# A change to a kernel

A Trainium2 kernel in Tile for eight cores. Each change is traced through the code before it is run; then its result is given, and at the end why.

## The inputs

The reference program's inputs, by name, type and shape, before any split over the cores:

~~~text
x: bfloat16 [16, 128, 512]
ctx_512: bfloat16 [16, 128, 128]
L0_ffn_gate_weight: bfloat16 [32, 512]
L0_ffn_e_bias: bfloat16 [32]
L0_ffn_w1: bfloat16 [32, 256, 512]
L0_ffn_w2: bfloat16 [32, 512, 256]
L0_ffn_w3: bfloat16 [32, 256, 512]
L0_ffn_shared_w1: bfloat16 [256, 512]
L0_ffn_shared_w2: bfloat16 [512, 256]
L0_ffn_shared_w3: bfloat16 [256, 512]
~~~

## The kernel

This version passes the check below. Parts that the changes do not touch are left out, as marked.

~~~python
import concourse.bass as bass
from concourse import mybir
FH = mybir.dt.float16
BF = mybir.dt.bfloat16
F32 = mybir.dt.float32
I32 = mybir.dt.int32
ALU = mybir.AluOpType
ACT = mybir.ActivationFunctionType
AX = mybir.AxisListType
CORES = ("core_a", "core_b", "hbm")
GROUPS = [list(range(8))]
D = 512
NE = 4
NT = 4
NF = 5
NS = NT * 128
NTOK = 2048
NPAD = NTOK + 128 * NF
EPS = 1e-5
def input_shard_spec():
    return {
        "x": (CORES, None, None),
        "ctx_512": (CORES, None, None),
        "L0_ffn_w1": (CORES, None, None),
        "L0_ffn_w2": (CORES, None, None),
        "L0_ffn_w3": (CORES, None, None),
    }
def kernel(tc, ins, outs):
# ... lines 29 to 31 left out
    xg = nc.dram_tensor("xg", [NPAD, D], BF)
    part = nc.dram_tensor("part", [NPAD, D], BF)
# ... lines 34 to 38 left out
    ):
        def ps_s(shape, name, dt=F32):
            return ps.tile(shape, dt, name=name, tag="s", bufs=2)
        def ps_tp(shape, name, dt=BF):
            return ps.tile(shape, dt, name=name, tag="tp", bufs=2)
        def ps_av(shape, name, dt=F32):
            return ps.tile(shape, dt, name=name, tag="av", bufs=2)
        xs = cst.tile([128, 2, D], BF, name="xs")
        cx = cst.tile([128, 2, 128], BF, name="cx")
# ... lines 48 to 50 left out
        gwn = cst.tile([32, D], BF, name="gwn")
        nc.scalar.dma_start(out=gwn[:], in_=ins["L0_ffn_gate_weight"][:, :])
        ebb = cst.tile([128, 32], BF, name="ebb")
        nc.scalar.dma_start(out=ebb[:], in_=ins["L0_ffn_e_bias"][:].unsqueeze(0).to_broadcast([128, 32]))
        NW = NE + 1
        natw = wts.tile([128, 3 * NW, 1024], BF, name="natw")
# ... lines 57 to 67 left out
        ident = cst.tile([128, 128], BF, name="ident")
        nc.vector.memset(ident[:], 1.0)
        nc.gpsimd.affine_select(ident[:], ident[:], pattern=[[-1, 128]], compare_op=ALU.is_equal, fill=0.0, base=0, channel_multiplier=1)
        mhalf = cst.tile([128, 2], F32, name="mhalf")
        nc.gpsimd.memset(mhalf[:], -0.5)
        cm = cst.tile([128, 2, 2, 8, 2, 2, 16], BF, name="cm")
        vx = cst.tile([128, 2, 8, 17], BF, name="vx")
        nc.vector.memzero(cm[:, 0])
        nc.vector.memzero(cm[:, 1])
        nc.vector.memset(vx[:, :, :, 16:17], 1.0)
        def copy_keys(b):
            for j in range(2):
                nc.gpsimd.tensor_copy(cm[:, b, j, :, :, j, :], cx[:, b, :].rearrange("p (k d) -> p k d", k=8).unsqueeze(2).to_broadcast([128, 8, 2, 16]))
        h1 = cst.tile([128, 2, D], F32, name="h1")
        q = cst.tile([128, 2, D], BF, name="q")
        qT = cst.tile([128, 2, 4, 128], BF, name="qT")
        kbd = cst.tile([128, 2, 4, 2, 128], BF, name="kbd")
        def stats(src, tag):
            st = wk.tile([128, 6], F32, name=tag + "st")
            nc.vector.bn_stats(st[:], src)
            mv = wk.tile([128, 2], F32, name=tag + "mv")
            nc.vector.bn_aggr(mv[:], st[:])
            ve = wk.tile([128, 1], F32, name=tag + "ve")
            nc.vector.tensor_scalar(out=ve[:], in0=mv[:, 1:2], scalar1=EPS, scalar2=None, op0=ALU.add)
            r = wk.tile([128, 1], F32, name=tag + "r")
            nc.gpsimd.tensor_tensor(r[:], ve[:], mhalf[:, 0:1], ALU.pow)
            return mv, r
        wT = wts.tile([128, NW, 3, 1024], BF, name="wT")
        w1T = [wT[:, e, 0].rearrange("p (c i) -> p c i", c=4) for e in range(NW)]
        w3T = [wT[:, e, 1].rearrange("p (c i) -> p c i", c=4) for e in range(NW)]
        w2T = [wT[:, e, 2].rearrange("p (k d) -> p k d", k=2) for e in range(NW)]
        def w_unit(e, i, eng):
            tile, cols = (ps_tp([128, 1024], "wtp"), 0) if eng == "v" else (ps_s([128, 1024], "wts", BF), 0)
            tp = tile[:]
# ... lines 102 to 111 left out
        wunits = [(e, i) for e in [NE, 0, 1, 2, 3] for i in range(3)]
        def scores(b, cc, gp):
            sp = ps_s([128, 2, 2, 2, 128], "sp")
            for c2 in range(2):
                for j in range(2):
                    for gi in range(2):
                        rows = slice(64 * gp + 32 * gi, 64 * gp + 32 * gi + 32)
                        nc.tensor.matmul(sp[:, gi, c2, j, :], lhsT=kbd[rows, b, 2 * cc + c2, j, :], rhs=qT[rows, b, 2 * cc + c2, :], start=True, stop=True)
            p = wk.tile([128, 2, 2, 2, 128], BF, name=f"pT{cc}{gp}")
            nc.scalar.activation(p[:], sp[:], ACT.Exp)
            return p
        def keysT(b):
            ktp = ps_tp([128, 4, 2, 128], "ktp")
            for c in range(4):
                for j in range(2):
                    nc.tensor.transpose(ktp[:, c, j, :], cm[:, b, j, 2 * c:2 * c + 2].rearrange("p k r j d -> p (k r j d)"), ident[:])
            nc.vector.tensor_copy(kbd[:, b, 0:2], ktp[:, 0:2])
            nc.scalar.activation(kbd[:, b, 2:4], ktp[:, 2:4], ACT.Copy)
        def queriesT(b):
            qtp = ps_tp([128, 4, 128], "qtp")
            for c in range(4):
                nc.tensor.transpose(qtp[:, c, :], q[:, b, 128 * c:128 * c + 128], ident[:])
            nc.vector.tensor_copy(qT[:, b], qtp[:])
        def make_q(b, mv, r):
            rq = wk.tile([128, 1], F32, name="rq")
            nc.vector.tensor_scalar(out=rq[:], in0=r[:], scalar1=0.25, scalar2=None, op0=ALU.mult)
            nc.vector.tensor_scalar(out=q[:, b, :], in0=xs[:, b, :], scalar1=mv[:, 0:1], scalar2=rq[:], op0=ALU.subtract, op1=ALU.mult)
        def normalise(b, pT, v=None, bs=None):
            if v is None:
                v, bs = vx[:, b], slice(b, b + 1)
            for hf in range(2):
                av = ps_av([128, 16, 17], "av")
                for hh in range(16):
                    h = 16 * hf + hh
                    c, g, j = h // 8, (h % 8) // 2, h % 2
                    nc.tensor.matmul(av[:, hh, :], lhsT=pT[c // 2][g // 2][:, g % 2, c % 2, j, :], rhs=v[:, h // 4, :], start=True, stop=True)
                rc = wk.tile([128, 16], F32, name="rc")
                nc.vector.reciprocal(rc[:], av[:, :, 16])
                at = wk.tile([128, 1, 256], F32, name="at")
                nc.vector.tensor_tensor(at[:, 0].rearrange("p (h d) -> p h d", d=16), av[:, :, 0:16], rc[:].unsqueeze(2).to_broadcast([128, 16, 16]), ALU.mult)
                cols = slice(256 * hf, 256 * hf + 256)
                nc.vector.tensor_tensor(h1[:, bs, cols], at[:], xs[:, bs, cols], ALU.add)
        ET = mybir.EngineType
        def take(n, eng):
            for _ in range(n):
                w_unit(*wunits.pop(0), eng)
        sel32 = cst.tile([128, 32], BF, name="sel32")
        eye2 = cst.tile([2, 2], F32, name="eye2")
        mx = cst.tile([128, 2], F32, name="mx")
        ksq = cst.tile([128, 2, 128], F32, name="ksq")
        qsq = [cst.tile([128, D], BF, name=f"qsq{b}") for b in range(2)]
        qn = cst.tile([128, 64], F32, name="qn")
        kn = cst.tile([128, 16], F32, name="kn")
        mxb = cst.tile([128, 2], BF, name="mxb")
        mr2 = cst.tile([2, 1], F32, name="mr2")
        mqs = cst.tile([1, 2], F32, name="mqs")
        safe = cst.tile([1, 1], F32, name="safe")
        unsafe = cst.tile([1, 1], I32, name="unsafe")
        zw = cst.tile([128, D], BF, name="zw")
        nc.vector.memset(zw[:], 0.0)
        def warm(n, dm):
            for _ in range(n):
                nc.tensor.matmul(dm[:], lhsT=zw[:, 0:128], rhs=zw[:], start=True, stop=True)
        with tc.manual_schedule(engines={ET.PE, ET.Activation, ET.DVE, ET.Pool}):
            dm = ps_av([128, D], "dm")
            warm(5, dm)
            copy_keys(0)
            s0 = stats(xs[:, 0, :], "l1")
            s1 = stats(xs[:, 1, :], "l1")
            copy_keys(1)
            for b in range(2):
                nc.gpsimd.tensor_copy(vx[:, b, :, 0:16], cx[:, b, :].rearrange("p (k d) -> p k d", k=8))
            keysT(0)
            warm(2, dm)
            make_q(0, *s0)
            queriesT(0)
            make_q(1, *s1)
            pA = {}
            pA[0, 0, 0] = scores(0, 0, 0)
            pA[0, 0, 1] = scores(0, 0, 1)
            keysT(1)
            queriesT(1)
            nc.gpsimd.tensor_tensor(ksq[:], cx[:], cx[:], ALU.mult)
            for b in range(2):
                nc.gpsimd.tensor_tensor(qsq[b][:], q[:, b], q[:, b], ALU.mult)
            nc.gpsimd.tensor_copy(eye2[:], ident[0:2, 0:2])
            pA[0, 1, 0] = scores(0, 1, 0)
            take(1, "v")
            nc.vector.tensor_reduce(kn[:], ksq[:].rearrange("p b (k d) -> p (b k) d", d=16), axis=AX.X, op=ALU.add)
            nc.vector.tensor_reduce(mx[:, 1:2], kn[:], axis=AX.X, op=ALU.max)
            pA[0, 1, 1] = scores(0, 1, 1)
            take(1, "v")
            gtp = ps_tp([128, 4, 32], "gtp")
            for c in range(4):
                nc.tensor.transpose(gtp[:, c, :], gwn[:, 128 * c:128 * c + 128], ident[0:32, 0:32])
            gwT = cst.tile([128, 4, 32], BF, name="gwT")
            nc.vector.tensor_copy(gwT[:], gtp[:])
            pA[1, 0, 0] = scores(1, 0, 0)
            take(1, "v")
            nc.vector.tensor_reduce(qn[:, 0:32], qsq[0][:].rearrange("p (h d) -> p h d", d=16), axis=AX.X, op=ALU.add)
            normalise(0, [[pA[0, c, g] for g in range(2)] for c in range(2)])
            pA[1, 0, 1] = scores(1, 0, 1)
            take(1, "v")
            nc.vector.tensor_reduce(qn[:, 32:64], qsq[1][:].rearrange("p (h d) -> p h d", d=16), axis=AX.X, op=ALU.add)
            nc.vector.tensor_reduce(mx[:, 0:1], qn[:], axis=AX.X, op=ALU.max)
            nc.vector.tensor_scalar(out=mxb[:], in0=mx[:], scalar1=1.02, scalar2=None, op0=ALU.mult)
            pA[1, 1, 0] = scores(1, 1, 0)
            take(1, "v")
            mp = ps_tp([2, 128], "mp")
            nc.tensor.transpose(mp[:], mxb[:], ident[:])
            nc.vector.tensor_reduce(mr2[:], mp[:], axis=AX.X, op=ALU.max)
            pA[1, 1, 1] = scores(1, 1, 1)
            take(1, "v")
            mq = ps_tp([1, 2], "mq", F32)
            nc.tensor.matmul(mq[:], lhsT=mr2[:], rhs=eye2[:], start=True, stop=True)
            nc.vector.tensor_copy(mqs[:], mq[:])
            nc.vector.tensor_scalar(out=safe[:], in0=mqs[:, 0:1], scalar1=mqs[:, 1:2], scalar2=3600.0, op0=ALU.mult, op1=ALU.is_le)
            nc.vector.tensor_scalar(out=unsafe[:], in0=safe[:], scalar1=-1.0, scalar2=1.0, op0=ALU.mult, op1=ALU.add)
            take(1, "v")
            with nc.allow_low_precision(reason="0/1 values"):
                nc.vector.tensor_reduce(sel32[:], ident[:].rearrange("p (g h) -> p h g", g=4), axis=AX.X, op=ALU.add)
            normalise(1, [[pA[1, c, g] for g in range(2)] for c in range(2)])
        slow = nc.values_load(unsafe[0:1, 0:1], min_val=0, max_val=1)
        with tc.If(slow > 0):
            with tc.For_i(0, 2, 1) as bi:
                qTf = wk.tile([128, 4, 128], BF, name="qTf", bufs=1)
                kf = wk.tile([128, 4, 2, 128], BF, name="kf", bufs=1)
                vf = wk.tile([128, 8, 17], BF, name="vf", bufs=1)
# ... lines 240 to 242 left out
                m = wk.tile([128, 4, 4, 2], F32, name="m")
                for g in range(4):
                    sp = ps_s([128, 4, 2, 128], "sp")
                    for c in range(4):
                        nc.tensor.matmul(sp[:, c], lhsT=qTf[32 * g:32 * g + 32, c, :], rhs=kf[32 * g:32 * g + 32, c].rearrange("p j t -> p (j t)"), start=True, stop=True)
                    nc.vector.tensor_reduce(m[:, :, g, :], sp[:], axis=AX.X, op=ALU.max)
                mn = wk.tile([128, 4, 32], BF, name="mn")
                nc.vector.tensor_scalar(out=mn[:], in0=m[:].rearrange("p c g j -> p (c g j)").unsqueeze(1).to_broadcast([128, 4, 32]), scalar1=-1.0, scalar2=None, op0=ALU.mult)
                mtp = ps_tp([128, 128], "mtp")
                nc.tensor.transpose(mtp[:], mn[:].rearrange("p a h -> p (a h)"), ident[:])
                mT = wk.tile([128, 128], BF, name="mT")
                nc.vector.tensor_copy(mT[:], mtp[:])
                pT = [[None, None], [None, None]]
                for cc in range(2):
                    for gp in range(2):
                        sp = ps_s([128, 2, 2, 2, 128], "sp")
                        for gi in range(2):
                            g = 2 * gp + gi
                            rows = slice(32 * g, 32 * g + 32)
                            for c2 in range(2):
                                c = 2 * cc + c2
                                for j in range(2):
                                    h = 8 * c + 2 * g + j
                                    nc.tensor.matmul(sp[:, gi, c2, j, :], lhsT=kf[rows, c, j, :], rhs=qTf[rows, c, :], start=True, stop=False)
                                    nc.tensor.matmul(sp[:, gi, c2, j, :], lhsT=sel32[rows, h:h + 1].to_broadcast([32, 128]), rhs=mT[rows, :], start=False, stop=True)
                        p = wk.tile([128, 2, 2, 2, 128], BF, name=f"pT{cc}{gp}")
                        nc.scalar.activation(p[:], sp[:], ACT.Exp)
                        pT[cc][gp] = p
                normalise(None, pT, vf, bass.ds(bi, 1))
        xrow = [cst.tile([128, D], BF, name=f"xrow{b}") for b in range(2)]
        xnT = cst.tile([128, 4, 2, 128], BF, name="xnT")
        identh = cst.tile([128, 128], FH, name="identh")
        nc.gpsimd.tensor_copy(identh[:], ident[:])
        cT = cst.tile([32, 2, 128], FH, name="cT")
        cme = cst.tile([128, 64], FH, name="cme")
        xgv = xg[0:NTOK, :].rearrange("(r b p) f -> r b p f", r=8, b=2)
        partv = part[0:NTOK, :].rearrange("(r b p) f -> r b p f", r=8, b=2)
        iota_i = cst.tile([128, NS], I32, name="iota_i")
        nc.gpsimd.iota(iota_i[:], pattern=[[1, NS]], base=1, channel_multiplier=0)
        iota1 = cst.tile([128, NS], FH, name="iota1")
        nc.gpsimd.tensor_copy(iota1[:], iota_i[:])
        dump_i = cst.tile([128, NF], I32, name="dump_i")
        nc.gpsimd.iota(dump_i[:], pattern=[[128, NF]], base=NTOK, channel_multiplier=1)
        dump = cst.tile([128, NF], F32, name="dump")
        nc.gpsimd.tensor_copy(dump[:], dump_i[:])
        tri = cst.tile([128, 2, 128], F32, name="tri")
# ... lines 289 to 292 left out
        emask = cst.tile([128, 4], F32, name="emask")
# ... lines 294 to 296 left out
        amask = cst.tile([128, 2], F32, name="amask")
        nc.gpsimd.tensor_tensor(amask[:], emask[:, 0:2], emask[:, 2:4], ALU.add)
        bc_i = cst.tile([128, 4], I32, name="bc_i")
        nc.gpsimd.iota(bc_i[:], pattern=[[-2048, 4]], base=-8192, channel_multiplier=64)
        bc_f = cst.tile([128, 4], F32, name="bc_f")
        nc.gpsimd.tensor_copy(bc_f[:], bc_i[:])
        basec = cst.tile([128, 4], FH, name="basec")
        nc.gpsimd.tensor_tensor(basec[:], bc_f[:], emask[:], ALU.mult)
        tc_i = cst.tile([128, 2], I32, name="tc_i")
        nc.gpsimd.iota(tc_i[:], pattern=[[-64, 2]], base=0, channel_multiplier=1)
        half2 = cst.tile([128, 2], F32, name="half2")
# ... lines 308 to 310 left out
        ones2 = cst.tile([128, 2], FH, name="ones2")
        nc.gpsimd.tensor_copy(ones2[:], half2[:])
        tc_f = cst.tile([128, 2], F32, name="tc_f")
        nc.gpsimd.tensor_copy(tc_f[:], tc_i[:])
        tcol2 = cst.tile([128, 2], FH, name="tcol2")
        nc.gpsimd.tensor_tensor(tcol2[:], tc_f[:], half2[:], ALU.mult)
        basea = cst.tile([128, 1], FH, name="basea")
        own = cst.tile([128, 4], F32, name="own")
        nc.gpsimd.tensor_tensor(own[:], basec[:], emask[:], ALU.mult)
        for e in range(1, 4):
            nc.gpsimd.tensor_tensor(own[:, 0:1], own[:, 0:1], own[:, e:e + 1], ALU.add)
        nc.gpsimd.tensor_copy(basea[:], own[:, 0:1])
        NK = 12
        ci = cst.tile([128, NK], I32, name="ci")
        nc.gpsimd.iota(ci[:], pattern=[[128, NK]], base=NS, channel_multiplier=0)
        thr = cst.tile([128, NK], F32, name="thr")
        nc.gpsimd.tensor_copy(thr[:], ci[:])
        ci2 = cst.tile([128, NF], I32, name="ci2")
        nc.gpsimd.iota(ci2[:], pattern=[[1, NF]], base=0, channel_multiplier=0)
        fio = cst.tile([128, NF], F32, name="fio")
        nc.gpsimd.tensor_copy(fio[:], ci2[:])
        zeros64 = cst.tile([128, 64], F32, name="zeros64")
        nc.gpsimd.memset(zeros64[:], 0.0)
        zrow = cst.tile([128, 2, D], BF, name="zrow")
# ... lines 335 to 337 left out
        for k in range(NF):
            rs = slice(NTOK + 128 * k, NTOK + 128 * k + 128)
            nc.sync.dma_start(out=part[rs, :], in_=zrow[:, 0, :])
            nc.sync.dma_start(out=xg[rs, :], in_=zrow[:, 0, :])
        with (
            tc.collective(replica_groups=GROUPS, shared_outs=[cme[:], xg[0:NTOK, :]], sems=3) as cc,
            tc.manual_schedule(engines={ET.PE, ET.Activation, ET.DVE}),
        ):
            sems = cc.sems
            incs = [None] * 3
            dm = ps_av([128, D], "dm")
            warm(8, dm)
            sB = [stats(h1[:, b, :], "l2") for b in range(2)]
            xns, xlos, xtps = [], [], []
            for b in range(2):
                mv, r = sB[b]
                xn = wk.tile([128, D], F32, name="xn")
                mr_ = wk.tile([128, 1], F32, name="mr_")
                nc.vector.tensor_scalar(out=mr_[:], in0=mv[:, 0:1], scalar1=r[:], scalar2=-1.0, op0=ALU.mult, op1=ALU.mult)
                nc.vector.tensor_scalar(out=xrow[b][:], in0=h1[:, b, :], scalar1=r[:], scalar2=mr_[:], op0=ALU.mult, op1=ALU.add)
                nc.scalar.activation(xn[:], h1[:, b, :], ACT.Identity, bias=mr_[:], scale=r[:])
                incs[b] = cc.remote_dma_broadcast_einops(xgv[:, b], xrow[b][:], remote_sem=sems[b], repeat="R p f -> S R p f")
                xtp = ps_tp([128, 2, 4, 128], "xtp")
                for c in range(4):
                    nc.tensor.transpose(xtp[:, 0, c, :], xrow[b][:, 128 * c:128 * c + 128], ident[:])
                xlo = wk.tile([128, D], BF, name="xlo")
                nc.vector.tensor_tensor(xlo[:], xn[:], xrow[b][:], ALU.subtract)
                xtps.append(xtp)
                xlos.append(xlo)
                warm(1, dm)
            lg = ps_av([128, 2, 32], "lg")
            for b in range(2):
                for c in range(4):
                    nc.tensor.transpose(xtps[b][:, 1, c, :], xlos[b][:, 128 * c:128 * c + 128], ident[:])
                xloT = wk.tile([128, 4, 128], BF, name="xloT")
                nc.vector.tensor_copy(xnT[:, :, b, :], xtps[b][:, 0])
                nc.scalar.activation(xloT[:], xtps[b][:, 1], ACT.Copy)
                warm(1, dm)
                for c in range(4):
                    nc.tensor.matmul(lg[:, b, :], lhsT=xnT[:, c, b, :], rhs=gwT[:, c, :], start=(c == 0), stop=False)
                for c in range(4):
                    nc.tensor.matmul(lg[:, b, :], lhsT=xloT[:, c, :], rhs=gwT[:, c, :], start=False, stop=(c == 3))
            G2 = [128, 2, 8]
            en = wk.tile([128, 2, 32], F32, name="en")
            nc.scalar.activation(en[:], lg[:], ACT.Exp, scale=-1.0)
            for _ in range(4):
                take(1, "a")
                warm(2, dm)
            nc.vector.tensor_scalar(out=en[:], in0=en[:], scalar1=1.0, scalar2=None, op0=ALU.add)
            sc = wk.tile([128, 2, 32], F32, name="sc")
            nc.vector.reciprocal(sc[:], en[:])
            sf = wk.tile([128, 2, 8, 4], F32, name="sf")
            nc.vector.tensor_tensor(sf[:].rearrange("p b g k -> p b (g k)"), sc[:], ebb[:].unsqueeze(1).to_broadcast([128, 2, 32]), ALU.add)
            hi = wk.tile([128, 2, 8, 2], F32, name="hi")
            lo = wk.tile([128, 2, 8, 2], F32, name="lo")
            nc.vector.tensor_tensor(hi[:], sf[:, :, :, 0:2], sf[:, :, :, 2:4], ALU.max)
            nc.vector.tensor_tensor(lo[:], sf[:, :, :, 0:2], sf[:, :, :, 2:4], ALU.min)
            t1 = wk.tile(G2, F32, name="t1")
            t2 = wk.tile(G2, F32, name="t2")
            t3 = wk.tile(G2, F32, name="t3")
# ... lines 398 to 401 left out
            gs = wk.tile(G2, F32, name="gs")
            nc.vector.tensor_tensor(gs[:], t1[:], t2[:], ALU.add)
            v8 = wk.tile(G2, F32, name="v8")
# ... lines 405 to 407 left out
            gr = wk.tile(G2, F32, name="gr")
            for b in range(2):
                nc.vector.match_replace(gr[:, b], v8[:, b], gs[:, b], -3.0e38)
            ms = wk.tile([128, 2, 8, 4], F32, name="ms")
            nc.vector.scalar_tensor_tensor(out=ms[:].rearrange("p b g k -> p (b g) k"), in0=gr[:].rearrange("p b g -> p (b g)").unsqueeze(2).to_broadcast([128, 16, 4]), scalar=-2.9e38, in1=sf[:].rearrange("p b g k -> p (b g) k"), op0=ALU.is_lt, op1=ALU.mult)
            v8b = wk.tile(G2, F32, name="v8b")
            mr = wk.tile([128, 2, 32], F32, name="mr")
            cw = wk.tile([128, 2, 32], F32, name="cw")
            sw = wk.tile([128, 2], F32, name="sw")
# ... lines 417 to 424 left out
            cwn = wk.tile([128, 2, 32], FH, name="cwn")
            nc.vector.tensor_tensor(cwn[:], cw[:], sw[:].unsqueeze(2).to_broadcast([128, 2, 32]), ALU.mult)
            ctp = ps_tp([32, 2, 128], "ctp", FH)
            for b in range(2):
                nc.tensor.transpose(ctp[:, b], cwn[:, b], identh[:])
            nc.vector.tensor_copy(cT[:], ctp[:])
            take(len(wunits), "a")
            warm(3, dm)
            incs[2] = cc.remote_dma_broadcast_einops(cme[:], cT[:].rearrange("e b t -> e (b t)"), remote_sem=sems[2], rearrange="R (S e) (g t) -> S (e R g) t", sizes={"e": 4, "g": 4})
            cc.wait_inc(sems[2], incs[2], acquire=[cme[:]])
            for b in range(2):
                cc.wait_inc(sems[b], incs[b], acquire=[xgv[:, b]])
        BC = lambda t, shape: t.to_broadcast(shape)
        mk = cst.tile([128, 64], F32, name="mk")
        cs = cst.tile([128, 64], F32, name="cs")
        mka = cst.tile([128, 2, 64], F32, name="mka")
        am = amask[:].unsqueeze(2).to_broadcast([128, 2, 64])
        off = cst.tile([128, 2], F32, name="off")
        oA = cst.tile([128, NS], FH, name="oA")
        oB = cst.tile([128, NS], FH, name="oB")
        vbd = cst.tile([128, 2, 64], FH, name="vbd")
        wbd = cst.tile([128, 2, 64], FH, name="wbd")
        bp2 = cst.tile([128, NT, 4], F32, name="bp2")
        idx = cst.tile([128, NT, NE], I32, name="idx")
        wv = cst.tile([128, NT, NE], F32, name="wv")
        nb = cst.tile([128, NE], F32, name="nb")
        ohs = [cst.tile([128, NS], FH, name=f"oh{pr}") for pr in range(2)]
        nc.gpsimd.tensor_tensor(wbd[:], cme[:].unsqueeze(1).to_broadcast([128, 2, 64]), am, ALU.mult)
        with tc.manual_schedule(engines={ET.PE, ET.Activation, ET.DVE}):
            nc.vector.tensor_scalar(out=mk[:], in0=cme[:], scalar1=0.0, scalar2=None, op0=ALU.is_gt)
            nc.vector.tensor_tensor_scan(cs[:], mk[:], zeros64[:], 0.0, ALU.add, ALU.add)
            nc.vector.tensor_tensor(mka[:], mk[:].unsqueeze(1).to_broadcast([128, 2, 64]), am, ALU.mult)
            offp = ps_tp([128, 2], "offp", F32)
            for i in range(2):
                nc.tensor.matmul(offp[:, i:i + 1], lhsT=tri[:, i], rhs=cs[:, 63:64], start=True, stop=True)
            nc.vector.tensor_copy(off[:], offp[:, 0:2])
            nc.vector.scalar_tensor_tensor(out=vbd[:], in0=cs[:].unsqueeze(1).to_broadcast([128, 2, 64]), scalar=off[:, 0:1], in1=mka[:], op0=ALU.add, op1=ALU.mult)
            nc.vector.tensor_scalar(out=oA[:], in0=iota1[:], scalar1=off[:, 0:1], scalar2=None, op0=ALU.is_gt)
            nc.vector.tensor_scalar(out=oB[:], in0=iota1[:], scalar1=off[:, 1:2], scalar2=-1.0, op0=ALU.is_gt, op1=ALU.mult)
            bp = ps_av([128, NT, 4], "bp")
            gps = []
            for pr in range(2):
                rw = slice(64 * pr, 64 * pr + 64)
                gp = ps_s([128, 2, 512], "gp")
                gps.append(gp)
                for o, st in ((oA, True), (oB, False)):
                    nc.tensor.matmul(gp[:, 0, :], lhsT=vbd[rw].rearrange("p a t -> p (a t)"), rhs=o[rw], start=st, stop=not st)
            ips = []
            for pr in range(2):
                nc.vector.tensor_tensor(ohs[pr][:], gps[pr][:, 0, :], iota1[:], ALU.is_equal)
                ip = ps_av([128, NT, 2], "ip")
                ips.append(ip)
                for j in range(NT):
                    nc.tensor.matmul(ip[:, j, :], lhsT=ohs[pr][:, 128 * j:128 * j + 128], rhs=tcol2[:], start=True, stop=True)
                if pr == 0:
                    for j in range(NT):
                        nc.tensor.matmul(bp[:, j, :], lhsT=oA[:, 128 * j:128 * j + 128], rhs=basec[:], start=True, stop=False)
                        nc.tensor.matmul(bp[:, j, :], lhsT=oB[:, 128 * j:128 * j + 128], rhs=basec[:], start=False, stop=True)
                    nc.vector.scalar_tensor_tensor(out=bp2[:], in0=bp[:], scalar=8192.0, in1=dump[:, 0:NT].unsqueeze(2).to_broadcast([128, NT, 4]), op0=ALU.add, op1=ALU.min)
                if pr == 0:
                    nc.vector.tensor_tensor(idx[:, :, 0:2], ips[0][:], bp2[:, :, 0:2], ALU.add)
                else:
                    nc.vector.tensor_tensor(idx[:, :, 2:4], ips[1][:], bp2[:, :, 2:4], ALU.add)
        for pr in range(2):
            rw = slice(64 * pr, 64 * pr + 64)
            for o, st in ((oA, True), (oB, False)):
                nc.tensor.matmul(gps[pr][:, 1, :], lhsT=wbd[rw].rearrange("p a t -> p (a t)"), rhs=o[rw], start=st, stop=not st)
            ow = wk.tile([128, NS], FH, name="ow")
            nc.vector.tensor_tensor(ow[:], gps[pr][:, 1, :], ohs[pr][:], ALU.mult)
            wvp = ps_av([128, NT, 2], "wvp")
            for j in range(NT):
                nc.tensor.matmul(wvp[:, j, :], lhsT=ow[:, 128 * j:128 * j + 128], rhs=ones2[:], start=True, stop=True)
            nc.vector.tensor_copy(wv[:, :, 2 * pr:2 * pr + 2], wvp[:])
        V = nc.vector
        S3 = [128, NE, NF]
        kx = cst.tile([128, NE, NK], F32, name="kx")
        X = cst.tile([128, NE], F32, name="X")
        Xc = cst.tile([128, NE], F32, name="Xc")
        Y = cst.tile([128, NE], F32, name="Y")
        c1 = cst.tile(S3, F32, name="c1")
        sel = cst.tile(S3, F32, name="sel")
        bs3 = cst.tile(S3, F32, name="bs3")
        basef = cst.tile([128, NF], F32, name="basef")
        selp = cst.tile([128, NF], F32, name="selp")
        thA = cst.tile([128, NF], F32, name="thA")
        thB = cst.tile([128, NF], F32, name="thB")
        flx = cst.tile([128, NF + 1 + NE], F32, name="flx")
        flxi = cst.tile([128, NF + 1 + NE], I32, name="flxi")
        sb0 = cst.tile([128, NE], F32, name="sb0")
        def plan():
            nbp = ps_av([128, NE], "nbp")
            nc.tensor.matmul(nbp[:], lhsT=cs[:, 63:64].to_broadcast([128, 128]), rhs=emask[:], start=True, stop=True)
            V.tensor_copy(nb[:], nbp[:])
            V.tensor_tensor(kx[:], nb[:].unsqueeze(2).to_broadcast([128, NE, NK]), thr[:].unsqueeze(1).to_broadcast([128, NE, NK]), ALU.is_gt)
            V.tensor_reduce(X[:], kx[:], axis=AX.X, op=ALU.add)
            V.tensor_tensor_scan(Xc[:], X[:], zeros64[:, 0:NE], 0.0, ALU.add, ALU.add)
            V.tensor_tensor(Y[:], Xc[:], X[:], ALU.subtract)
            fb = fio[:].unsqueeze(1).to_broadcast(S3)
            V.tensor_tensor(c1[:], Y[:].unsqueeze(2).to_broadcast(S3), fb, ALU.is_le)
            V.tensor_tensor(sel[:], Xc[:].unsqueeze(2).to_broadcast(S3), fb, ALU.is_gt)
            V.tensor_tensor(sel[:], sel[:], c1[:], ALU.mult)
            V.scalar_tensor_tensor(out=bs3[:], in0=Y[:].unsqueeze(2).to_broadcast(S3), scalar=-128.0, in1=thr[:, 0:NF].unsqueeze(1).to_broadcast(S3), op0=ALU.mult, op1=ALU.add)
            V.tensor_tensor(bs3[:], bs3[:], sel[:], ALU.mult)
            V.tensor_reduce(basef[:], bs3[:].rearrange("p e f -> p f e"), axis=AX.X, op=ALU.add)
            V.tensor_tensor(c1[:], sel[:], emask[:].unsqueeze(2).to_broadcast(S3), ALU.mult)
            V.tensor_reduce(selp[:], c1[:].rearrange("p e f -> p f e"), axis=AX.X, op=ALU.add)
            V.tensor_scalar(out=selp[:], in0=selp[:], scalar1=-8192.0, scalar2=8192.0, op0=ALU.mult, op1=ALU.add)
            V.tensor_tensor(selp[:], selp[:], basef[:], ALU.subtract)
            V.tensor_scalar(out=thA[:], in0=selp[:], scalar1=off[:, 0:1], scalar2=None, op0=ALU.add)
            V.tensor_scalar(out=thB[:], in0=selp[:], scalar1=off[:, 1:2], scalar2=None, op0=ALU.add)
            V.tensor_tensor(c1[:], sel[:], fio[:, 0:NE].unsqueeze(2).to_broadcast(S3), ALU.mult)
            V.tensor_reduce(flx[:, 0:NF], c1[:].rearrange("p e f -> p f e"), axis=AX.X, op=ALU.add)
            V.tensor_scalar(out=sb0[:], in0=Y[:], scalar1=float(NF), scalar2=None, op0=ALU.max)
            V.tensor_tensor(flx[:, NF + 1:], Xc[:], sb0[:], ALU.subtract)
            V.tensor_scalar(out=flx[:, NF + 1:], in0=flx[:, NF + 1:], scalar1=0.0, scalar2=None, op0=ALU.max)
            V.tensor_reduce(flx[:, NF:NF + 1], flx[:, NF + 1:], axis=AX.X, op=ALU.max)
            V.tensor_copy(flxi[:], flx[:])
            V.tensor_tensor(sb0[:], sb0[:], Y[:], ALU.subtract)
            V.tensor_scalar(out=sb0[:], in0=sb0[:], scalar1=128.0, scalar2=float(NS), op0=ALU.mult, op1=ALU.add)
        fA = cst.tile([128, NF, 128], FH, name="fA")
        fB = cst.tile([128, NF, 128], FH, name="fB")
        iotab = cst.tile([64, NF, 128], F32, name="iotab")
        v1 = cst.tile([128, 64], FH, name="v1")
        fo = cst.tile([64, NF, 128], FH, name="fo")
        fw = cst.tile([64, NF, 128], FH, name="fw")
        fidx = cst.tile([128, NF], I32, name="fidx")
        fwv = cst.tile([128, NF], F32, name="fwv")
        fbp = cst.tile([128, NF], F32, name="fbp")
        def further_lists():
            SF = [128, NF, 128]
            ib = iota1[:, 0:128].unsqueeze(1).to_broadcast(SF)
            V.tensor_tensor(fA[:], ib, thA[:].unsqueeze(2).to_broadcast(SF), ALU.is_gt)
            V.tensor_tensor(fB[:], ib, thB[:].unsqueeze(2).to_broadcast(SF), ALU.is_gt)
            V.tensor_tensor(fA[:], fA[:], fB[:], ALU.subtract)
            V.tensor_tensor(iotab[:], iota1[0:64, 0:128].unsqueeze(1).to_broadcast([64, NF, 128]), basef[0:64, :].unsqueeze(2).to_broadcast([64, NF, 128]), ALU.add)
            V.tensor_tensor(v1[:], vbd[:, 0], vbd[:, 1], ALU.add)
            for l, dst, oth, op in ((v1, fo, iotab, ALU.is_equal), (cme, fw, fo, ALU.mult)):
                gp = ps_s([64, 2, 512], "fgp")
                for h, (f0, f1) in enumerate(((0, 4), (4, NF))):
                    n = 128 * (f1 - f0)
                    nc.tensor.matmul(gp[:, h, 0:n], lhsT=l[:], rhs=fA[:, f0:f1].rearrange("p f s -> p (f s)"), start=True, stop=True)
                    V.tensor_tensor(dst[:, f0:f1].rearrange("p f s -> p (f s)"), gp[:, h, 0:n], oth[:, f0:f1].rearrange("p f s -> p (f s)"), op)
            bp = ps_av([128, NF], "fbpp")
            for f in range(NF):
                nc.tensor.matmul(bp[:, f:f + 1], lhsT=fA[:, f], rhs=basea[:], start=True, stop=True)
            V.scalar_tensor_tensor(out=fbp[:], in0=bp[:], scalar=8192.0, in1=dump[:], op0=ALU.add, op1=ALU.min)
            ip = ps_av([128, 2, NF], "fip")
            for f in range(NF):
                nc.tensor.matmul(ip[:, 0, f:f + 1], lhsT=fo[:, f], rhs=tcol2[0:64, 0:1], start=True, stop=True)
                nc.tensor.matmul(ip[:, 1, f:f + 1], lhsT=fw[:, f], rhs=ones2[0:64, 0:1], start=True, stop=True)
            V.tensor_tensor(fidx[:], ip[:, 0], fbp[:], ALU.add)
            V.tensor_copy(fwv[:], ip[:, 1])
        res = h1
        aS = cst.tile([128, 2, 256], BF, name="aS")
        def shared_up():
            for mm in range(2):
                gu = ps_s([128, 2, 512], "gus")
                for i, w in enumerate((w1T, w3T)):
                    for c in range(4):
                        nc.tensor.matmul(gu[:, i, 0:256], lhsT=w[NE][:, c, 128 * mm:128 * mm + 128], rhs=xnT[:, c].rearrange("p b t -> p (b t)"), start=(c == 0), stop=(c == 3))
                sg = wk.tile([128, 512], F32, name="sg")
                nc.scalar.activation(sg[:, 0:256], gu[:, 0, 0:256], ACT.Silu)
                nc.vector.tensor_tensor(aS[:, mm, :], sg[:, 0:256], gu[:, 1, 0:256], ALU.mult)
        def shared_down():
            for b in range(2):
                yp = ps_av([128, D], "yp")
                for k in range(2):
                    nc.tensor.matmul(yp[:], lhsT=aS[:, k, 128 * b:128 * b + 128], rhs=w2T[NE][:, k, :], start=(k == 0), stop=(k == 1))
                nc.vector.tensor_tensor(res[:, b, :], yp[:], h1[:, b, :], ALU.add)
        SYNC = mybir.DependencyInfo(mybir.DependencyClass.Sync, mybir.DependencyReason.DATA)
        prev, pprev = [], []
        xrs = {}
        def gather(key, icol):
            xr = wk.tile([128, D], BF, name="xr", bufs=8)
            nc.gpsimd.indirect_dma_start(out=xr[:], out_offset=None, in_=xg[:, :], in_offset=bass.IndirectOffsetOnAxis(ap=icol, axis=0))
            xrs[key] = xr
        def rowsT(key, xT, j):
            tp = ps_tp([128, 4, 128], "gtp2")
            for c in range(4):
                nc.tensor.transpose(tp[:, c, :], xrs[key][:, 128 * c:128 * c + 128], ident[:])
            nc.vector.tensor_copy(xT[:, :, 128 * j:128 * j + 128], tp[:])
        def ffn_tiles(w1, w3, w2, xT, idxs, wvs, same=False):
            nonlocal prev, pprev
            nt = len(idxs)
            n = 128 * nt
            aT = wk.tile([128, 2, NS], BF, name="aT")
            for mm in range(2):
                gu = ps_s([128, 2, 512], "gu")
                for i, w in enumerate((w1, w3)):
                    for c in range(4):
                        nc.tensor.matmul(gu[:, i, 0:n], lhsT=w[:, c, 128 * mm:128 * mm + 128], rhs=xT[:, c, 0:n], start=(c == 0), stop=(c == 3))
                sg = wk.tile([128, 512], F32, name="sg")
                nc.scalar.activation(sg[:, 0:n], gu[:, 0, 0:n], ACT.Silu)
                nc.vector.tensor_tensor(aT[:, mm, 0:n], sg[:, 0:n], gu[:, 1, 0:n], ALU.mult)
            if same:
                cur, prev = prev, pprev
            else:
                cur = []
            for j in range(nt):
                yp = ps_av([128, D], "yp")
                for k in range(2):
                    nc.tensor.matmul(yp[:], lhsT=aT[:, k, 128 * j:128 * j + 128], rhs=w2[:, k, :], start=(k == 0), stop=(k == 1))
                ys = wk.tile([128, D], BF, name="ys", bufs=6)
                if j == 1:
                    nc.vector.tensor_scalar(out=ys[:], in0=yp[:], scalar1=wvs[j], scalar2=None, op0=ALU.mult)
                else:
                    nc.scalar.activation(ys[:], yp[:], ACT.Copy, scale=wvs[j])
                sct = nc.gpsimd.indirect_dma_start(out=part[:, :], out_offset=bass.IndirectOffsetOnAxis(ap=idxs[j], axis=0), in_=ys[:], in_offset=None, compute_op=ALU.add)
                for o in cur:
                    tc.declare_no_dep(sct.ins, o.ins, reason="slots of one expert are distinct tokens")
                for o in prev:
                    tc.add_manual_dep(sct.ins, o.ins.name, SYNC, reason="same rows may be accumulated by the tiles before")
                cur.append(sct)
            pprev, prev = prev, cur
        def expert(e, parts):
            xT = wk.tile([128, 4, NS], BF, name="xT")
            for j0, j1 in parts:
                for j in range(j0, j1):
                    rowsT((e, j), xT, j)
                sl = slice(128 * j0, 128 * j1)
                ffn_tiles(w1T[e], w3T[e], w2T[e], xT[:, :, sl], [idx[:, j, e:e + 1] for j in range(j0, j1)], [wv[:, j, e:e + 1] for j in range(j0, j1)], j0 > 0)
        def further_weights():
            for f in range(NF):
                ef = nc.values_load(flxi[0:1, f:f + 1], min_val=0, max_val=NE - 1, engines=[ET.SP])
                nc.sync.dma_start(out=natw[:, 3 * f:3 * f + 3], in_=wT[:, bass.ds(ef, 1)].rearrange("p e u f -> p (e u) f"))
        def further(f):
            xT = wk.tile([128, 4, 128], BF, name="xTf")
            ic = fidx[:, f:f + 1]
            rowsT(("f", f), xT, 0)
            ffn_tiles(natw[:, 3 * f].rearrange("p (c i) -> p c i", c=4), natw[:, 3 * f + 1].rearrange("p (c i) -> p c i", c=4), natw[:, 3 * f + 2].rearrange("p (k d) -> p k d", k=2), xT, [ic], [fwv[:, f:f + 1]])
        tiles = []
        for u in ((0,), ("f", 0), (1,), ("f", 1), ("f", 2), (2,), ("f", 3), ("f", 4), (3,)):
            if len(u) == 2:
                tiles.append((u, fidx[:, u[1]:u[1] + 1]))
            else:
                tiles += [((u[0], j), idx[:, j, u[0]:u[0] + 1]) for j in range(NT)]
        def G(n):
            for _ in range(n):
                gather(*tiles.pop(0))
        ALL = [(0, NT)]
        with tc.manual_schedule(engines={ET.Pool}):
            G(4)
            shared_up()
            plan()
            further_weights()
            further_lists()
            G(4)
            expert(0, ALL)
            G(2)
            shared_down()
            further(0)
            G(2)
            expert(1, ALL)
            G(2)
            further(1)
            G(2)
            further(2)
            G(2)
            expert(2, ALL)
            G(2)
            further(3)
            G(1)
            further(4)
            expert(3, [(0, 2), (2, NT)])
        more = nc.values_load(flxi[0:1, NF:NF + 1], min_val=0, max_val=16)
        with tc.If(more > 0, preferred_fallthrough_block=False):
            sb = cst.tile([128, 1], F32, name="sb")
            for e in range(NE):
# ... lines 693 to 696 left out
                with tc.For_i(0, extra, 1):
                    iot = wk.tile([128, 128], F32, name="iot")
                    nc.vector.tensor_scalar(out=iot[:], in0=iota1[:, 0:128], scalar1=sb[:], scalar2=None, op0=ALU.add)
                    nc.vector.tensor_scalar(out=sb[:], in0=sb[:], scalar1=128.0, scalar2=None, op0=ALU.add)
                    xA = wk.tile([128, 128], FH, name="xA")
                    nc.vector.tensor_scalar(out=xA[:], in0=iot[:], scalar1=off[:, 0:1], scalar2=None, op0=ALU.is_gt)
                    xB = wk.tile([128, 128], FH, name="xB")
                    nc.vector.tensor_scalar(out=xB[:], in0=iot[:], scalar1=off[:, 1:2], scalar2=-1.0, op0=ALU.is_gt, op1=ALU.mult)
                    bp = ps_av([128, 1], "bpo")
                    nc.tensor.matmul(bp[:], lhsT=xA[:], rhs=basec[:, e:e + 1], start=True, stop=False)
                    nc.tensor.matmul(bp[:], lhsT=xB[:], rhs=basec[:, e:e + 1], start=False, stop=True)
                    bpo = wk.tile([128, 1], F32, name="bpo2")
                    nc.vector.scalar_tensor_tensor(out=bpo[:], in0=bp[:], scalar=8192.0, in1=dump[:, 0:1], op0=ALU.add, op1=ALU.min)
                    gp = ps_s([128, 2, 512], "gpo")
                    for i, l in enumerate((vbd, wbd)):
                        nc.tensor.matmul(gp[:, i, 0:128], lhsT=l[rw].rearrange("p a t -> p (a t)"), rhs=xA[rw], start=True, stop=False)
                        nc.tensor.matmul(gp[:, i, 0:128], lhsT=l[rw].rearrange("p a t -> p (a t)"), rhs=xB[rw], start=False, stop=True)
                    oho = wk.tile([128, 128], FH, name="oho")
                    nc.vector.tensor_tensor(oho[:], gp[:, 0, 0:128], iot[:], ALU.is_equal)
                    owo = wk.tile([128, 128], FH, name="owo")
                    nc.vector.tensor_tensor(owo[:], gp[:, 1, 0:128], oho[:], ALU.mult)
                    ipo = ps_av([128, 2], "ipo")
                    nc.tensor.matmul(ipo[:, 0:1], lhsT=oho[:], rhs=tcol2[:, a:a + 1], start=True, stop=True)
                    nc.tensor.matmul(ipo[:, 1:2], lhsT=owo[:], rhs=ones2[:, a:a + 1], start=True, stop=True)
                    idxo = wk.tile([128, 1], I32, name="idxo")
                    nc.vector.tensor_tensor(idxo[:], ipo[:, 0:1], bpo[:], ALU.add)
                    wvo = wk.tile([128, 1], F32, name="wvo")
                    nc.vector.tensor_copy(wvo[:], ipo[:, 1:2])
                    xr = wk.tile([128, D], BF, name="xr", bufs=8)
                    nc.gpsimd.indirect_dma_start(out=xr[:], out_offset=None, in_=xg[:, :], in_offset=bass.IndirectOffsetOnAxis(ap=idxo[:], axis=0))
                    tp = ps_tp([128, 4, 128], "gtp2")
                    for c in range(4):
                        nc.tensor.transpose(tp[:, c, :], xr[:, 128 * c:128 * c + 128], ident[:])
                    xTo = wk.tile([128, 4, 128], BF, name="xTo")
                    nc.vector.tensor_copy(xTo[:], tp[:])
                    aTo = wk.tile([128, 2, 128], BF, name="aTo")
                    for mm in range(2):
# ... lines 734 to 737 left out
                        sg = wk.tile([128, 512], F32, name="sg")
# ... lines 739 to 743 left out
                    ys = wk.tile([128, D], BF, name="ys", bufs=6)
                    nc.scalar.activation(ys[:], yp[:], ACT.Copy, scale=wvo[:])
                    sct = nc.gpsimd.indirect_dma_start(out=part[:, :], out_offset=bass.IndirectOffsetOnAxis(ap=idxo[:], axis=0), in_=ys[:], in_offset=None, compute_op=ALU.add)
                    for o in prev:
                        tc.add_manual_dep(sct.ins, o.ins.name, SYNC, reason="same rows may be accumulated by the last expert")
        a2 = [natw[:, 4 * b:4 * b + 4].rearrange("p u (r d) -> p (u r) d", r=2) for b in range(2)]
        fa = [cst.tile([128, 8, D], BF, name=f"fa_{b}") for b in range(2)]
        with tc.collective(replica_groups=GROUPS, shared_outs=a2 + [t[:] for t in fa], sems=4) as cc:
            sems = cc.sems
            incs = []
            for b in range(2):
                incs.append(cc.remote_dma_broadcast_einops(a2[b], partv[:, b], remote_sem=sems[b], rearrange="R S p f -> S p R f"))
                for o in prev:
                    tc.add_manual_dep(cc.last_trigger.ins, o.ins.name, SYNC, reason="every scatter of the last expert")
            for b in range(2):
                dm = ps_tp([128, D], "dm", F32)
                warm(24 if b == 0 else 2, dm)
                cc.wait_inc(sems[b], incs[b], acquire=[a2[b]])
                fin = cst.tile([128, D], BF, name=f"fin{b}")
                yp = ps_av([128, D], "yp")
                for rr in range(8):
                    nc.tensor.matmul(yp[:], lhsT=ident[:], rhs=a2[b][:, rr, :], start=(rr == 0), stop=(rr == 7))
                nc.vector.tensor_tensor(fin[:], yp[:], res[:, b, :], ALU.add)
                incs.append(cc.remote_dma_broadcast_einops(fa[b][:], fin[:], remote_sem=sems[2 + b], repeat="R p f -> S p R f"))
            for b in range(2):
                cc.wait_inc(sems[2 + b], incs[2 + b], acquire=[fa[b][:]])
# ... lines 770 to 772 left out
~~~

## The check

Each version is built for the chip and then run in the instruction-level simulator with its race detector on. The run must end, and the outputs must be finite and agree with the reference within bounds. A version can fail by a data race, a semaphore race, a deadlock, NaN or inf, wrong values, a read of memory that it has not written, or a refusal by the build. The simulator fills memory that was never written with NaN and refuses most reads of bytes that still belong to an earlier tile. Tile gives a tile its slot at its first write; tiles of one tag take their slots in the order in which the code first writes them, while other ready work may be reordered; a deadlock over slots is found when the kernel is built.

## Change 1, to the kernel above

~~~diff
--- before.py
+++ after.py
@@ -182,7 +182,7 @@
             for b in range(2):
                 nc.gpsimd.tensor_copy(vx[:, b, :, 0:16], cx[:, b, :].rearrange("p (k d) -> p k d", k=8))
             keysT(0)
-            warm(2, dm)
+            take(1, "a")
             make_q(0, *s0)
             queriesT(0)
             make_q(1, *s1)
@@ -208,28 +208,26 @@
             nc.vector.tensor_copy(gwT[:], gtp[:])
             pA[1, 0, 0] = scores(1, 0, 0)
             take(1, "v")
-            nc.vector.tensor_reduce(qn[:, 0:32], qsq[0][:].rearrange("p (h d) -> p h d", d=16), axis=AX.X, op=ALU.add)
+            pA[1, 0, 1] = scores(1, 0, 1)
             normalise(0, [[pA[0, c, g] for g in range(2)] for c in range(2)])
-            pA[1, 0, 1] = scores(1, 0, 1)
-            take(1, "v")
-            nc.vector.tensor_reduce(qn[:, 32:64], qsq[1][:].rearrange("p (h d) -> p h d", d=16), axis=AX.X, op=ALU.add)
+            pA[1, 1, 0] = scores(1, 1, 0)
+            take(2, "v")
+            pA[1, 1, 1] = scores(1, 1, 1)
+            take(2, "v")
+            for b in range(2):
+                nc.vector.tensor_reduce(qn[:, 32 * b:32 * b + 32], qsq[b][:].rearrange("p (h d) -> p h d", d=16), axis=AX.X, op=ALU.add)
             nc.vector.tensor_reduce(mx[:, 0:1], qn[:], axis=AX.X, op=ALU.max)
             nc.vector.tensor_scalar(out=mxb[:], in0=mx[:], scalar1=1.02, scalar2=None, op0=ALU.mult)
-            pA[1, 1, 0] = scores(1, 1, 0)
-            take(1, "v")
             mp = ps_tp([2, 128], "mp")
             nc.tensor.transpose(mp[:], mxb[:], ident[:])
             nc.vector.tensor_reduce(mr2[:], mp[:], axis=AX.X, op=ALU.max)
-            pA[1, 1, 1] = scores(1, 1, 1)
-            take(1, "v")
             mq = ps_tp([1, 2], "mq", F32)
             nc.tensor.matmul(mq[:], lhsT=mr2[:], rhs=eye2[:], start=True, stop=True)
+            with nc.allow_low_precision(reason="0/1 values"):
+                nc.vector.tensor_reduce(sel32[:], ident[:].rearrange("p (g h) -> p h g", g=4), axis=AX.X, op=ALU.add)
             nc.vector.tensor_copy(mqs[:], mq[:])
             nc.vector.tensor_scalar(out=safe[:], in0=mqs[:, 0:1], scalar1=mqs[:, 1:2], scalar2=3600.0, op0=ALU.mult, op1=ALU.is_le)
             nc.vector.tensor_scalar(out=unsafe[:], in0=safe[:], scalar1=-1.0, scalar2=1.0, op0=ALU.mult, op1=ALU.add)
-            take(1, "v")
-            with nc.allow_low_precision(reason="0/1 values"):
-                nc.vector.tensor_reduce(sel32[:], ident[:].rearrange("p (g h) -> p h g", g=4), axis=AX.X, op=ALU.add)
             normalise(1, [[pA[1, c, g] for g in range(2)] for c in range(2)])
         slow = nc.values_load(unsafe[0:1, 0:1], min_val=0, max_val=1)
         with tc.If(slow > 0):
@@ -346,25 +344,27 @@
             sems = cc.sems
             incs = [None] * 3
             dm = ps_av([128, D], "dm")
-            warm(8, dm)
+            take(1, "a")
+            warm(3, dm)
             sB = [stats(h1[:, b, :], "l2") for b in range(2)]
             xns, xlos, xtps = [], [], []
             for b in range(2):
                 mv, r = sB[b]
                 xn = wk.tile([128, D], F32, name="xn")
+                xns.append(xn)
                 mr_ = wk.tile([128, 1], F32, name="mr_")
                 nc.vector.tensor_scalar(out=mr_[:], in0=mv[:, 0:1], scalar1=r[:], scalar2=-1.0, op0=ALU.mult, op1=ALU.mult)
                 nc.vector.tensor_scalar(out=xrow[b][:], in0=h1[:, b, :], scalar1=r[:], scalar2=mr_[:], op0=ALU.mult, op1=ALU.add)
                 nc.scalar.activation(xn[:], h1[:, b, :], ACT.Identity, bias=mr_[:], scale=r[:])
                 incs[b] = cc.remote_dma_broadcast_einops(xgv[:, b], xrow[b][:], remote_sem=sems[b], repeat="R p f -> S R p f")
+            for b in range(2):
                 xtp = ps_tp([128, 2, 4, 128], "xtp")
                 for c in range(4):
                     nc.tensor.transpose(xtp[:, 0, c, :], xrow[b][:, 128 * c:128 * c + 128], ident[:])
                 xlo = wk.tile([128, D], BF, name="xlo")
-                nc.vector.tensor_tensor(xlo[:], xn[:], xrow[b][:], ALU.subtract)
+                nc.vector.tensor_tensor(xlo[:], xns[b][:], xrow[b][:], ALU.subtract)
                 xtps.append(xtp)
                 xlos.append(xlo)
-                warm(1, dm)
             lg = ps_av([128, 2, 32], "lg")
             for b in range(2):
                 for c in range(4):
@@ -428,8 +428,9 @@
             for b in range(2):
                 nc.tensor.transpose(ctp[:, b], cwn[:, b], identh[:])
             nc.vector.tensor_copy(cT[:], ctp[:])
-            take(len(wunits), "a")
-            warm(3, dm)
+            take(2, "a")
+            warm(2, dm)
+            assert not wunits
             incs[2] = cc.remote_dma_broadcast_einops(cme[:], cT[:].rearrange("e b t -> e (b t)"), remote_sem=sems[2], rearrange="R (S e) (g t) -> S (e R g) t", sizes={"e": 4, "g": 4})
             cc.wait_inc(sems[2], incs[2], acquire=[cme[:]])
             for b in range(2):
@@ -469,6 +470,9 @@
                 gps.append(gp)
                 for o, st in ((oA, True), (oB, False)):
                     nc.tensor.matmul(gp[:, 0, :], lhsT=vbd[rw].rearrange("p a t -> p (a t)"), rhs=o[rw], start=st, stop=not st)
+            for j in range(NT):
+                nc.tensor.matmul(bp[:, j, :], lhsT=oA[:, 128 * j:128 * j + 128], rhs=basec[:], start=True, stop=False)
+                nc.tensor.matmul(bp[:, j, :], lhsT=oB[:, 128 * j:128 * j + 128], rhs=basec[:], start=False, stop=True)
             ips = []
             for pr in range(2):
                 nc.vector.tensor_tensor(ohs[pr][:], gps[pr][:, 0, :], iota1[:], ALU.is_equal)
@@ -477,9 +481,6 @@
                 for j in range(NT):
                     nc.tensor.matmul(ip[:, j, :], lhsT=ohs[pr][:, 128 * j:128 * j + 128], rhs=tcol2[:], start=True, stop=True)
                 if pr == 0:
-                    for j in range(NT):
-                        nc.tensor.matmul(bp[:, j, :], lhsT=oA[:, 128 * j:128 * j + 128], rhs=basec[:], start=True, stop=False)
-                        nc.tensor.matmul(bp[:, j, :], lhsT=oB[:, 128 * j:128 * j + 128], rhs=basec[:], start=False, stop=True)
                     nc.vector.scalar_tensor_tensor(out=bp2[:], in0=bp[:], scalar=8192.0, in1=dump[:, 0:NT].unsqueeze(2).to_broadcast([128, NT, 4]), op0=ALU.add, op1=ALU.min)
                 if pr == 0:
                     nc.vector.tensor_tensor(idx[:, :, 0:2], ips[0][:], bp2[:, :, 0:2], ALU.add)
@@ -636,11 +637,14 @@
                     tc.add_manual_dep(sct.ins, o.ins.name, SYNC, reason="same rows may be accumulated by the tiles before")
                 cur.append(sct)
             pprev, prev = prev, cur
-        def expert(e, parts):
+        def rows(e, parts):
             xT = wk.tile([128, 4, NS], BF, name="xT")
+            for j in range(NT):
+                rowsT((e, j), xT, j)
+            return xT
+        def expert(e, parts, xT=None):
+            xT = xT or rows(e, parts)
             for j0, j1 in parts:
-                for j in range(j0, j1):
-                    rowsT((e, j), xT, j)
                 sl = slice(128 * j0, 128 * j1)
                 ffn_tiles(w1T[e], w3T[e], w2T[e], xT[:, :, sl], [idx[:, j, e:e + 1] for j in range(j0, j1)], [wv[:, j, e:e + 1] for j in range(j0, j1)], j0 > 0)
         def further_weights():
@@ -653,7 +657,7 @@
             rowsT(("f", f), xT, 0)
             ffn_tiles(natw[:, 3 * f].rearrange("p (c i) -> p c i", c=4), natw[:, 3 * f + 1].rearrange("p (c i) -> p c i", c=4), natw[:, 3 * f + 2].rearrange("p (k d) -> p k d", k=2), xT, [ic], [fwv[:, f:f + 1]])
         tiles = []
-        for u in ((0,), ("f", 0), (1,), ("f", 1), ("f", 2), (2,), ("f", 3), ("f", 4), (3,)):
+        for u in ((0,), (1,), (2,), ("f", 0), ("f", 1), ("f", 2), ("f", 3), ("f", 4), (3,)):
             if len(u) == 2:
                 tiles.append((u, fidx[:, u[1]:u[1] + 1]))
             else:
@@ -663,28 +667,24 @@
                 gather(*tiles.pop(0))
         ALL = [(0, NT)]
         with tc.manual_schedule(engines={ET.Pool}):
+            G(8)
+            shared_up()
+            xT0 = rows(0, ALL)
             G(4)
-            shared_up()
             plan()
             further_weights()
+            expert(0, ALL, xT0)
             further_lists()
-            G(4)
-            expert(0, ALL)
-            G(2)
+            xT1 = rows(1, ALL)
+            G(3)
+            expert(1, ALL, xT1)
             shared_down()
-            further(0)
-            G(2)
-            expert(1, ALL)
-            G(2)
-            further(1)
-            G(2)
-            further(2)
             G(2)
             expert(2, ALL)
-            G(2)
-            further(3)
-            G(1)
-            further(4)
+            for f in range(NF):
+                if f < 4:
+                    G(1)
+                further(f)
             expert(3, [(0, 2), (2, NT)])
         more = nc.values_load(flxi[0:1, NF:NF + 1], min_val=0, max_val=16)
         with tc.If(more > 0, preferred_fallthrough_block=False):
@@ -757,7 +757,7 @@
                     tc.add_manual_dep(cc.last_trigger.ins, o.ins.name, SYNC, reason="every scatter of the last expert")
             for b in range(2):
                 dm = ps_tp([128, D], "dm", F32)
-                warm(24 if b == 0 else 2, dm)
+                warm(7 if b == 0 else 0, dm)
                 cc.wait_inc(sems[b], incs[b], acquire=[a2[b]])
                 fin = cst.tile([128, D], BF, name=f"fin{b}")
                 yp = ps_av([128, D], "yp")
~~~

### Trace

1. Hunks in order.
 - First block: `warm(2, dm)` becomes `take(1, "a")` (tag "s").
 - Its tail: scores, takes, `qn` reduces, `mp`/`mq` and `sel32` are reordered (tags "s", "tp", "av", `pT..`).
 - Collective: `take(1, "a")`, fewer `warm`, and a split loop with `xns`.
 - Its end: `take(2, "a")`, `warm(2, dm)` and an assert.
 - Lists: the `bp` matmuls move ahead of `ips`.
 - `rows` is split from `expert`, and the `tiles` order and `G` counts change ("xr" with 8 slots, "xT", `part` scatters).
 - Final block: `warm(7 or 0)`.

2. Does `assert not wunits` hold? There are 5*3 = 15 units. The first block takes 1 ("a"), then 1, 1, 1, 2, 2, which makes 8. The collective takes 1 (9), four in the loop (13), then 2 (15). The list is empty, so the assert holds and every `wT` unit is written before `shared_up`. The body of `w_unit` is partly left out; its printed line gives "a" a "s" tile of 128x1024 BF, 2 KiB, inside the slot size set by `sp` (4 KiB).

3. Can the early "a" unit block the manual order? PE order is keysT(0), unit, queriesT(0), scores(0,0,0), scores(0,0,1). The unit takes one "s" slot, the first scores the other, and the second scores wait for the unit's evacuation. The unit reads `natw`, whose loads precede the block, and `ident`; neither comes from later work in the block. `dm` now ends at `warm(5, dm)` and frees its "av" slot sooner. No cycle is visible in the printed lines.

4. Does raising `scores(1, 0, 1)` above `normalise(0, ...)` need more `pT01` slots than exist? The `wk` pool line is left out. However, `stats` writes both `l1mv` tiles before `make_q(0, *s0)` reads the first, on DVE in manual order. One buffer would already deadlock the original, so `wk` has at least 2. Each pT tag has exactly two tiles before normalise(1), so two slots suffice. `pA[1,1,0]` uses the second `pT10` slot, likewise.

5. Are the reduces ordered after their inputs? `qsq` is written by Pool before them; `mx[:, 1:2]` is still written after `kn`; `mx[:, 0:1]` is written before `mxb`. Then `mp` reads `mxb`, `mr2` reads `mp`, `mq` reads `mr2` and `eye2`. DVE does `sel32` between `mr2` and `mqs`, reading only `ident`, and its low-precision context moves with it. PE reaches `mp` after two takes whose "tp" tiles DVE empties earlier in its order. No wait points backwards.

6. The collective loop keeps both `xn` alive: two tiles of a tag with at least two slots. Act writes xn0 and xn1, then DVE reads `xns[0]` and `xns[1]`. Pairs of `mr_`, `xlo` and `xtp` also fit two slots. `xtp` is 2*4*128*2 = 2048 bytes, one bank. PE transposes need `xrow[b]`, written by DVE before either `xlo`. The broadcasts read `xrow`, and the same `incs[b]` meet the same `sems[b]`. `dm` and `lg` fill the two "av" slots as before.

7. Lists: `bp` is now first written before `ip`. Slots: bp in A, ip0 in B, ip1 needs one of them. DVE order is ohs0, bp2, idx01, ohs1, idx23. `bp2` frees A before ohs1, which the ip1 matmuls need anyway, so there is no cycle. Each `j` pair is start/accumulate back to back. By the Trainium skill's PSUM page a later start clears bits over the bank, not data, so finished columns survive. `oA` and `oB` come earlier on DVE with semaphores by Tile.

8. Gather numbering, 8 "xr" slots: e0 is 0-3, e1 is 4-7, e2 is 8-11, f0-f4 are 12-16, e3 is 17-20. The counts 8+4+3+2+4 = 21 match 4*4+5.
 - G(8) fills all slots.
 - G(4), 8-11, needs 0-3, read by `rows(0)` just before.
 - G(3), 12-14, needs 4-6, read by `rows(1)`. `fidx` is written in `further_lists` before that.
 - G(2), 15-16: 15 needs 7, already read. 16 needs slot 0, held by tile 8, key (2,0), which is read only in the following `expert(2)`.

9. Does tile 16 deadlock? Pool is in manual order and stops at that gather until PE transposes (2,0). That transpose needs gather 8 (issued earlier on Pool) and a "tp" slot; the copy after it needs an "xT" slot. The third `xT` reuses that of expert 0, whose matmuls are earlier. Work ahead of it on PE, Act and DVE is expert 1 and `shared_down`. Expert 1's `ys` tiles 6 and 7 of the six-slot tag need scatters of expert 0, already ahead on Pool, and expert 1's own scatters also precede the gather. PE, Act and DVE are not manual here. Nothing needed by the transpose stands behind the gather on Pool, so it is a stall and not a cycle.

10. The rest: f=0 issues 17, which needs 9; then 18 needs 10 and 19 needs 11, all read by expert 2. At f=3, 20 needs 12, read by `further(0)`. Expert 3 reads 17-20 and `further(4)` reads 16. Each key is in `xrs` before its `rowsT`.

11. Scatters to `part`: groups are now e0, e1, e2, f0 to f4, e3a, e3b. `tc.add_manual_dep` ties each to all of the previous group, hence transitively. For e3b, `cur, prev = prev, pprev` gives cur = e3a and prev = f4, and the final `prev` holds four scatters for the collective. BF rounding order of the sums shifts a little, as small as any reorder of such sums.

12. `natw`: `further_weights` copies after the takes have consumed it; the furthers read it later; `a2` is listed in `shared_outs`, after all of them in the code. `plan` sets `flxi` before `further_weights`, and `selp`, `thA`, `basef` before `further_lists`. `shared_down` still follows `shared_up` and changes `h1` only after the earlier readers.

13. `xT or rows(e, parts)` asks the truth of a tile; the printed lines define none, and an ordinary object is true. In the last block with `b == 1`, `dm` is made but never written. A slot is given at the first write, so it holds none, and nothing reads it. The warm output was never read, so removing it takes no value from any reader.

14. Weighing: no certain fault was found. The riskiest new access is gather 16, which waits on a reader later in the code; the order `G(2)` then `expert(2)`, with PE free of manual order, closes it. Residual doubt lies in the left-out lines of `w_unit` and the unused `dm`. The forecast is a pass.

Verdict before the run: it passes the check (chance of passing: 82 in 100).

### Result

The version passed the check.

## Why change 1 passed

A near version read memory that it had not written, or went out of bounds:

~~~text
concourse.bass_interp.WorkerFailure: Worker process crashed during simulation: 1 (exit code 1), 2 (exit code 1), 3 (exit code 1), 4 (exit code 1), 5 (exit code 1), 6 (exit code 1), 7 (exit code 1), 8 (exit code 1)
Worker 1 raised RuntimeError: Attempt to read data for sbuf tensor fidx_1094 (id: 173) accessed memory that's uninitialized
(The other workers' errors are in this exception's `raised`, and on stderr.)
~~~

From that version to this one:

~~~diff
--- before.py
+++ after.py
@@ -658,5 +658,5 @@
             ffn_tiles(natw[:, 3 * f].rearrange("p (c i) -> p c i", c=4), natw[:, 3 * f + 1].rearrange("p (c i) -> p c i", c=4), natw[:, 3 * f + 2].rearrange("p (k d) -> p k d", k=2), xT, [ic], [fwv[:, f:f + 1]])
         tiles = []
-        for u in ((0,), (1,), ("f", 0), ("f", 1), (2,), ("f", 2), ("f", 3), ("f", 4), (3,)):
+        for u in ((0,), (1,), (2,), ("f", 0), ("f", 1), ("f", 2), ("f", 3), ("f", 4), (3,)):
             if len(u) == 2:
                 tiles.append((u, fidx[:, u[1]:u[1] + 1]))
@@ -677,16 +677,13 @@
             further_lists()
             xT1 = rows(1, ALL)
-            G(4)
+            G(3)
             expert(1, ALL, xT1)
-            G(2)
-            further(0)
             shared_down()
-            G(1)
-            further(1)
             G(2)
             expert(2, ALL)
-            further(2)
-            further(3)
-            further(4)
+            for f in range(NF):
+                if f < 4:
+                    G(1)
+                further(f)
             expert(3, [(0, 2), (2, NT)])
         more = nc.values_load(flxi[0:1, NF:NF + 1], min_val=0, max_val=16)
~~~

The weakest place is the index read of a further-tile gather. `tiles` is consumed strictly by `tiles.pop(0)`, and `fidx` is written only in `further_lists()`, so no `("f", k)` entry may be popped earlier in the code.

Before `further_lists()` the version issues `G(8)` and `G(4)`, which is positions 0 to 11. With `((0,), (1,), (2,), ("f", 0), ...)` those are exactly the 4 tiles each of experts 0, 1 and 2, which read `idx`, already written. The first further tile is position 12, popped by the `G(3)` after `further_lists()`.

In the near version `("f", 0), ("f", 1)` stood before `(2,)`, at positions 8 and 9, so the `G(4)` before `plan()` popped them. Tile orders a read after writes that come earlier in the code; here none did, and Pool was in manual order. The message says `fidx_1094` was read while "uninitialized". It does not name the reader; in the code the only reads of `fidx` ahead of its write are the gathers of `("f", 0)` and `("f", 1)`. The reordered tuple alone moves both past the write.

The kernel before the change was safe because only `G(4)`, the tiles of expert 0, preceded `further_lists()`. The rule that decides comes from the code and the message.

The trace in hindsight. The forecast was right. Step 8 decided it: it numbered the tiles, put f0 to f4 at 12 to 16, and noted that `fidx` is written in `further_lists` before `G(3)`. Its counts recompute: 8+4+3+2+4 = 21 = 16+5, and tile 16 reuses the slot of tile 8. Step 14 ranked that slot wait above the `fidx` order that the near version broke.

Step 3 (source loads, evacuation of the "a" unit) rested on left-out lines, step 9 assumed two "xT" slots from an unprinted pool line, and step 13 guessed at a tile's truth value.

The pass settles the doubts over gather 16, the unwritten `dm` and `xT or rows(e, parts)` for the build and simulator; a chip was not run.

To carry over. When a change reorders a work list consumed by counted pops, number its entries and check that each pop count placed before a producer call reaches no entry whose index tile that call writes.
